# A change to a kernel

A Trainium2 kernel in raw Bass. Each change is traced through the code before it is run; then its result is given, and at the end why.

## The inputs

From the reference program:

~~~python
kernel_name = 'mk_adj_resnorm_d2_adj_r2_647bff'
_drawn_inputs = setup_inputs
def setup_inputs(seed: int=0):
    np.random.seed(seed)
    _w = jnp.asarray
    def _rec_inputs():
        import jax
        import jax.numpy as jnp
        _gk = jax.random.key(seed)
        x = -0.0002928 + 1 * jax.random.normal(jax.random.fold_in(_gk, 1), (2048, 512), jnp.float32)
        _w = (1.0 + jnp.arange(2048, dtype=jnp.float32)) ** (-0.5)
        _w = _w / _w.mean()
        _pij = jnp.clip(0.0078125 * _w[:, None] * _w[None, :], 0.0, 1.0)
        _a = jax.random.uniform(jax.random.fold_in(_gk, 2), (2048, 2048)) < _pij
        _af = _a.astype(jnp.float32)
        adj = _af
        return (x, adj)
    x, adj = _rec_inputs()
    def _L0_gnn_setup():
        import jax, jax.numpy as jnp
        import numpy as np
        N = 2048
        D_IN = 512
        H = 16
        DH = D_IN // H
        ALPHA = 0.2
        MASK_VAL = -65500.0
        key = jax.random.key(seed)
        ks = jax.random.split(key, 7)
        x = jax.random.normal(ks[0], (N, D_IN), dtype=jnp.float32)
        adj = jax.random.randint(ks[1], (N, N), 0, 2).astype(jnp.float32)
        s = 1.0 / np.sqrt(D_IN)
        W_seq = jax.random.normal(ks[2], (D_IN, D_IN), dtype=jnp.float32) * s
        a1 = jax.random.normal(ks[3], (DH,), dtype=jnp.float32) / np.sqrt(DH)
        a2 = jax.random.normal(ks[4], (DH,), dtype=jnp.float32) / np.sqrt(DH)
        W_out = jax.random.normal(ks[5], (D_IN, D_IN), dtype=jnp.float32) * s
        b_out = jax.random.normal(ks[6], (D_IN,), dtype=jnp.float32) * 0.01
        return {'x': x, 'adj': adj, 'W_seq': W_seq, 'a1': a1, 'a2': a2, 'W_out': W_out, 'b_out': b_out}
    _L0_gnn_all = _L0_gnn_setup()
    _L0_gnn_in = {k: v for k, v in _L0_gnn_all.items() if k in ('W_seq', 'a1', 'a2', 'W_out', 'b_out')}
    del _L0_gnn_all
    def _L1_gnn_setup():
        import jax, jax.numpy as jnp
        import numpy as np
        N = 4096
        D = 512
        def adjacent_mat(adj):
            adj = adj + jnp.eye(adj.shape[0], dtype=adj.dtype)
            deg = jnp.sum(adj, axis=1)
            dinv = jnp.where(deg > 0, deg ** (-0.5), 0.0).astype(adj.dtype)
            return dinv[:, None] * adj * dinv[None, :]
        key = jax.random.key(seed)
        k1, k2 = jax.random.split(key)
        x = jax.random.normal(k1, (N, D), dtype=jnp.float32)
        Coefficient2 = 1e-08 * jnp.ones((N, N), dtype=jnp.float32)
        A = jax.random.uniform(k2, (N, N), dtype=jnp.float32)
        return {'x': x, 'Coefficient2': Coefficient2, 'A': A}
    _L1_gnn_all = _L1_gnn_setup()
    _L1_gnn_in = {k: v for k, v in _L1_gnn_all.items() if k in ()}
    del _L1_gnn_all
    return {'x': x, 'adj': adj, 'L0_gnn_W_seq': _L0_gnn_in['W_seq'], 'L0_gnn_a1': _L0_gnn_in['a1'], 'L0_gnn_a2': _L0_gnn_in['a2'], 'L0_gnn_W_out': _L0_gnn_in['W_out'], 'L0_gnn_b_out': _L0_gnn_in['b_out']}
def setup_inputs(seed=0):
    import zlib
    import numpy as np
    out = dict(_drawn_inputs(seed))
    spreads = {}
    factors = {}
    for name, (base, spread) in spreads.items():
        noise = np.random.default_rng([zlib.crc32(name.encode()), seed]).standard_normal(out[name].shape)
        drawn = base * np.exp(spread * noise) if base else spread * noise
        out[name] = jnp.asarray(drawn.astype(out[name].dtype))
    for name, factor in factors.items():
        out[name] = (out[name] * factor).astype(out[name].dtype)
    return out
~~~

## The kernel

This version passes the check below. Parts that the changes do not touch are left out, as marked.

~~~python
import numpy as np
import concourse.bass as bass
from concourse import mybir
from contextlib import ExitStack
def gat_then_normalised_adjacency(nc, x, adj, w_seq, a1, a2, w_out, b_out, out, s1_rows, nonempty_row):
    f32, bf16, f16 = mybir.dt.float32, mybir.dt.bfloat16, mybir.dt.float16
    ALU, ACT, AX = mybir.AluOpType, mybir.ActivationFunctionType, mybir.AxisListType
    P = 128
    N, D = x.shape
    NT = N // P
    H = 16
    DH = D // H
    DV = DH + 1
    KC = D // P
# ... lines 15 to 17 left out
    SPLIT = 2.0 ** 11
    UNSPLIT = 1.0 / SPLIT
    TOP = 2.0 ** 14
    XS = 2.0 ** 9
    ZS = 2.0 ** 4
# ... lines 23 to 31 left out
    assert (2 * NV) % NZ == 0 and (2 * NT) % NG == 0
    ctx = ExitStack()
    with ctx:
        def sb(name, shape, dt):
            return ctx.enter_context(nc.sbuf_tensor(name, shape, dt))
        def sem(name):
            return ctx.enter_context(nc.semaphore(name))
        MT = sb("MT", [P, NT, N], bf16)
        SEQ = sb("SEQ", [P, NT, H, DV], f32)
        X1 = SEQ[:, :, :, :].rearrange("p t h d -> p t (h d)")
        RG = sb("RG", [P, 8192], f32)
# ... lines 43 to 45 left out
        RZ = sb("RZ", [P, 8192], f32)
# ... lines 47 to 56 left out
        hT, xr, vv, ee = wk[:, 0], wk[:, 1], wk[:, 2], wk[:, 3]
        wk2 = RZ[:, 6144:8192].rearrange("p (b u d) -> p b u d", b=2, u=2)
        rr, v2x = wk2[:, 0], wk2[:, 1]
        PNB = 2 * NT * 6 * DV
        RP = sb("RP", [P, 3 * NT * P], f32)
        assert PNB // 2 + NT * 5 * DV <= 3 * NT * P
        PN = RP[:, 0:PNB // 2].bitcast(f16).rearrange("p (u t c d) -> p u t c d", u=2, t=NT, c=6)
        o = PNB // 2
        T = RP[:, o:o + NT * 2 * DV].rearrange("p (t e d) -> p t e d", t=NT, e=2)
# ... lines 66 to 69 left out
        APN = RP[:, 0:2 * NT * P].rearrange("p (u t i) -> p u t i", u=2, t=NT)
        S2P = RP[:, 2 * NT * P:3 * NT * P].bitcast(bf16).rearrange("p (u t i) -> p u t i", u=2, t=NT)
        W5 = sb("W5", [P, 4, D], f32)
        WAtmp = W5[:, :, :].rearrange("p k (h d) -> p (k h) d", d=DH)
        BB = W5[:, 0, :]
        HC = W5[:, 2:4, :]
        s1T = W5[0:H, :, :].rearrange("p k d -> p (k d)")
# ... lines 77 to 86 stand in the diff
        red = sb("red", [P, 2, H], f32)
        KB = sb("KB", [P, 2, NT], f32)
        RS = sb("RS", [P, 2], f32)
        ROW = sb("ROW", [P, NT], f32)
        EMP = sb("EMP", [P, NT], f32)
        DINV = sb("DINV", [P, NT], f32)
        DSX = sb("DSX", [P, NT], f32)
        DSZ = sb("DSZ", [P, NT], f32)
        DSL = sb("DSL", [P, NT], f32)
        NEr = sb("NEr", [NT, P], bf16)
        RD = sb("RD", [P, NT], f32)
        AV = sb("AV", [P, 2, DH], f32)
        WA = sb("WA", [P, KC, 2 * H], f32)
        bst = sb("bst", [P, 2, 6], f32)
        mv = sb("mv", [P, 2, 2], f32)
        vps = sb("vps", [P, 2], f32)
        rstd = sb("rstd", [P, 2], f32)
        mhalf = sb("mhalf", [P, NT], f32)
        RMAX = bass.bass_isa.ReduceOp.max
        pb = [ctx.enter_context(nc.psum_tensor(f"bank{i}", [P, 512], f32)) for i in range(8)]
        consts = sem("consts")
# ... lines 108 to 113 left out
        wa_done = sem("wa_done")
        seq_ps = sem("seq_ps")
        s_ps = sem("s_ps")
        seq_sb = sem("seq_sb")
        s_sb = sem("s_sb")
        adjb_done = sem("adjb_done")
        mask_done = sem("mask_done")
        col_ps = sem("col_ps")
        mtA_ps = sem("mtA_ps")
        mtB_ps = sem("mtB_ps")
        mtA_sb = sem("mtA_sb")
        mtB_sb = sem("mtB_sb")
# ... lines 126 to 131 stand in the diff
        s1T_sb = sem("s1T_sb")
        s1_stored = sem("s1_stored")
        texp_in = sem("texp_in")
        texp_out = sem("texp_out")
        tabs_done = sem("tabs_done")
        ne_sb = sem("ne_sb")
        ne_stored = sem("ne_stored")
        ne_in = sem("ne_in")
# ... lines 140 to 153 left out
        deg_done = sem("deg_done")
        pow_done = sem("pow_done")
        row_done = sem("row_done")
        dscale = sem("dscale")
        wout_in = sem("wout_in")
        bb_in = sem("bb_in")
        xr_in = [sem(f"xr_in{u}") for u in range(2)]
# ... lines 161 to 168 stand in the diff
        v2x_done = sem("v2x_done")
        xh_done = sem("xh_done")
        xl_done = sem("xl_done")
        ap_in = [sem(f"ap_in{u}") for u in range(2)]
        s2_done = sem("s2_done")
        y_ps = sem("y_ps")
# ... lines 175 to 179 left out
        o2_ps = sem("o2_ps")
        ol_done = sem("ol_done")
        var2_done = sem("var2_done")
        rstd2_done = sem("rstd2_done")
        ov_done = sem("ov_done")
        out_ready = sem("out_ready")
        out_st = [sem(f"out_st{u}") for u in range(2)]
        class Steps:
            def __init__(self, s):
                self.s, self.n = s, 0
            def mark(self, ins):
                ins.then_inc(self.s, 1)
                self.n = self.n + 1
            def wait(self, eng):
                eng.wait_ge(self.s, self.n)
            def enter(self, i, start, per):
                self.base, self.start, self.per = self.n, start, per
                self.n = i * per + (self.base - start * per)
            def leave(self, end):
                self.n = self.base + (end - self.start) * self.per
        block = ctx.enter_context(nc.Block())
        DS = bass.ds
        def sums(b, n):
            return pb[b][:, 0:n * 4 * DV].rearrange("p (i e l d) -> p i e l d", i=n, e=2, l=2)
        @block.sync
        def _(sp):
            sp.dma_start(WS, w_seq.rearrange("(k p) d -> p k d", p=P)).then_inc(wseq_in, 16)
            for i, a in enumerate((a1, a2)):
                sp.dma_start(AV[:, i, :], a.rearrange("(o d) -> o d", o=1).broadcast_to([P, DH])).then_inc(a_in, 16)
            def load_x(t, u):
                sp.dma_start(xs[:, u, :], x[DS(t * P, P), :]).then_inc(x_in[u], 16)
            def load_adj(t, u):
                sp.dma_start(adj_f[:, u, :], adj[DS(t * P, P), :]).then_inc(adj_in[u], 16)
# ... lines 213 to 215 left out
            with sp.Fori(1, NT // 2) as p:
# ... lines 217 to 227 left out
            def load_s1(h, u):
                sp.dma_start(S1B[:, u, :], s1_rows[DS(h, 1), :].broadcast_to([P, N])).then_inc(s1b_in[u], 16)
# ... lines 230 to 233 left out
            sp.dma_start(NEB[:, :], nonempty_row.rearrange("(o n) -> o n", o=1).broadcast_to([P, N])).then_inc(ne_in, 16)
            with sp.Fori(1, H // 2) as p:
# ... lines 236 to 243 left out
            sp.dma_start(BB, b_out.rearrange("(o d) -> o d", o=1).broadcast_to([P, D])).then_inc(bb_in, 16)
            def load_xr(t, u):
                sp.dma_start(xr[:, u, :], x[DS(t * P, P), :]).then_inc(xr_in[u], 16)
            def load_ap(t, u):
                sp.dma_start(APN[:, u, :, :],
                             adj.rearrange("(t p) i -> p t i", p=P)[:, :, DS(t * P, P)]).then_inc(ap_in[u], 16)
# ... lines 250 to 256 left out
            with sp.Fori(1, NT // 2) as p:
                for u in range(2):
                    t = p * 2 + u
                    sp.wait_ge(var_done, t - 1)
                    load_xr(t, u)
            with sp.Fori(1, NT // 2) as p:
                for u in range(2):
                    t = p * 2 + u
                    sp.wait_ge(s2_done, t - 1)
                    load_ap(t, u)
            with sp.Fori(0, NT // 2) as p:
                for u in range(2):
                    t = p * 2 + u
                    sp.wait_ge(out_ready, t + 1)
                    sp.dma_start(out[DS(t * P, P), :], yw[:, u, :]).then_inc(out_st[u], 16)
            for u in range(2):
                sp.wait_ge(out_st[u], 16 * (NT // 2))
        @block.gpsimd
        def _(gp):
# ... lines 276 to 293 stand in the diff
                if not first:
                    gp.wait_ge(g_used, h * NT + (NG - NT))
                    gp.wait_ge(z_ready, h * NV - NV)
                    gp.wait_ge(g_ready, h * NT - NT)
                gp.tensor_copy(KB[:, u, :], S2[:, DS(h, 1), :].rearrange("p o t -> p (o t)")).then_inc(kb_ready, 1)
                seq_h = SEQ[:, :, DS(h, 1), :].rearrange("p t o d -> p t (o d)")
                for e, tab in enumerate((EE, FF)):
                    w = tab[:, DS(h, 1), :].rearrange("p o t -> p (o t)").unsqueeze(2).broadcast_to([P, NT, DV])
                    gp.tensor_tensor(V2[:, :, e, :], seq_h, w, ALU.mult).then_inc(v2_ready, 1)
            def combine(h, first=False):
                gp.wait_ge(bank_free, h * NB + 2 * NB)
                for e, tab in enumerate((AA, BBT)):
                    w = tab[:, DS(h, 1), :].rearrange("p o t -> p (o t)").unsqueeze(2).broadcast_to([P, NT, DV])
                    own.mark(gp.tensor_tensor(T[:, :, e, :], T[:, :, e, :], w, ALU.mult))
                own.wait(gp)
                if not first:
                    gp.wait_ge(hid_done, h)
                gp.tensor_tensor(ND[:, :, :], T[:, :, 0, :], T[:, :, 1, :], ALU.add).then_inc(comb_ready, 1)
# ... lines 312 to 317 stand in the diff
            with gp.Fori(1, H // 2 - 1) as p:
                own.enter(p, 1, own_per)
                for u in range(2):
                    prep(p * 2 + (u + 1), 1 - u)
                    combine(p * 2 + (u - 1))
                own.leave(H // 2 - 1)
            prep(H - 1, 1)
# ... lines 325 to 351 stand in the diff
                    last = mm(pb[4][:, 0:2 * H], xT[:, u, k * P:(k + 1) * P], WA[:, k, :], start=(k == 0), stop=(k == KC - 1))
                last.then_inc(s_ps, 1)
            def mask_tiles(t, u, banks_used=True):
                pe.wait_ge(adjb_done, t + 1)
                for j in range(NT):
                    last = mm(pb[7][:, j:j + 1], adj_b[:, u, j * P:(j + 1) * P], ones[:, 0:1], start=False, stop=True,
# ... lines 358 to 360 left out
                for half, (ps, evacuated, bank) in enumerate(((mtA_ps, mtA_sb, 5), (mtB_ps, mtB_sb, 6))):
                    if banks_used:
                        pe.wait_ge(evacuated, t)
                    bk = pb[bank][:, :].bitcast(bf16)
                    for jj in range(HALF):
                        j = half * HALF + jj
                        last = tr(bk[:, jj * P:(jj + 1) * P], mask_b[:, u, j * P:(j + 1) * P], idb[:, :])
                    last.then_inc(ps, 1)
# ... lines 369 to 376 stand in the diff
            x_transpose(2, 0)
            mask_tiles(1, 1)
            with pe.Fori(1, NT // 2 - 1) as p:
                for u in range(2):
                    t = p * 2 + u
                    seq_product(t, u)
                    x_transpose(t + 1, 1 - u)
                    mask_tiles(t, u)
            seq_product(NT - 2, 0)
            x_transpose(NT - 1, 1)
            mask_tiles(NT - 2, 0)
            seq_product(NT - 1, 1)
            mask_tiles(NT - 1, 1)
            pe.wait_ge(s_sb, NT)
            pe.wait_ge(seq_sb, NT)
            for t in range(NT):
                last = tr(pb[t // 4][0:H, (t % 4) * P:(t % 4 + 1) * P], S1[:, :, t], idf[:, :])
                if t % 4 == 3:
                    last.then_inc(s1T_ps, 1)
            tr(pb[4][0:NT, 0:P], EMP[:, :], idf[:, :]).then_inc(ne_ps, 1)
# ... lines 397 to 401 left out
            with pe.Fori(0, H // 2) as p:
                for u in range(2):
                    h = p * 2 + u
                    pe.wait_ge(pn_ready, h + 1)
                    for j in range(NT):
                        s = (u * NT + j) % NG
                        pe.wait_ge(g_ready, h * NT + (j + 1))
                        for i in range(NT):
# ... lines 410 to 412 left out
                            mm(pb[bank][:, c:c + 4 * DV], G[:, s, i * P:(i + 1) * P],
                               PN[:, u, j, 0:4, :].rearrange("p c d -> p (c d)"),
                               start=(j == 0 and i % IB == 0), stop=(j == NT - 1), skip_group_check=True)
                            last = mm(pb[bank][:, c + 2 * DV:c + 4 * DV], MT[:, j, i * P:(i + 1) * P],
# ... lines 417 to 420 left out
            pe.wait_ge(wout_in, 16)
            def hid_transpose(t, u):
                for k in range(KC):
                    last = tr(pb[u][:, k * P:(k + 1) * P], HC[:, u, k * P:(k + 1) * P], idf[:, :])
                last.then_inc(hT_ps, 1)
# ... lines 426 to 432 stand in the diff
            def hid_wait(t):
                pe.wait_ge(hc_done, t + 1)
            for t in range(2):
                hid_wait(t)
                hid_transpose(t, t)
# ... lines 438 to 441 left out
            with pe.Fori(1, NT // 2 - 1) as p:
# ... lines 443 to 450 left out
            def product(t, u, free, free_at, ready, moving, done, each=None):
                if free is not None:
                    pe.wait_ge(free, free_at)
                pe.wait_ge(ready, t + 1)
                for j in range(NT):
                    if each is not None:
                        pe.wait_ge(each, j + 1)
                    for l in range(2):
                        last = mm(pb[4 + 2 * u + l][:, :], S2P[:, u, j, :], moving[:, l, j, :],
                                  start=(j == 0), stop=(j == NT - 1))
                last.then_inc(done, 1)
            product(0, 0, bank_free, (H + 1) * NB, s2_done, XH, y_ps, each=xl_done)
            product(1, 1, None, 0, s2_done, XH, y_ps)
            with pe.Fori(1, NT // 2) as p:
                for u in range(2):
                    t = p * 2 + u
                    product(t, u, yv_done, t - 1, s2_done, XH, y_ps)
            product(0, 0, yv_done, NT - 1, pan_done, ZH, o2_ps, each=zl_done)
            product(1, 1, yv_done, NT, pan_done, ZH, o2_ps)
            with pe.Fori(1, NT // 2) as p:
                for u in range(2):
                    t = p * 2 + u
                    product(t, u, ov_done, t - 1, pan_done, ZH, o2_ps)
# ... lines 474 to 496 stand in the diff
            sc.wait_ge(texp_in, 1)
            A(FF, EE, ACT.Exp, scale=SLOPE).then_inc(act, 1)
            A(AA, AA, ACT.Exp, scale=1.0 - SLOPE).then_inc(act, 1)
            A(BBT, BBT, ACT.Exp, scale=SLOPE - 1.0).then_inc(act, 1)
            sc.wait_ge(act, 3)
            A(EE, EE, ACT.Exp).then_inc(texp_out, 1)
            def low_sums(h, first=False):
                sc.wait_ge(g_used, h * NT + (NT + NG))
                if not first:
                    sc.wait_ge(comb_ready, h)
                for b in range(NB):
                    n = min(IB, NT - b * IB)
                    A(T[:, b * IB:b * IB + n, :, :], sums(b, n)[:, :, :, 1, :], ACT.Copy, scale=UNSPLIT).then_inc(lo_out, 1)
            def high_operands(h, u):
                sc.wait_ge(v2_ready, h * 2 + 2)
                A(PN[:, u, :, 0:5:4, :], V2[:, :, :, :], ACT.Copy, scale=UNSPLIT).then_inc(hi_ready, 1)
            def att_head(h, u, lows=2, first=False, last=False):
                sc.wait_ge(s1b_in[u], (h - u) * 8 + 16)
                sc.wait_ge(kb_ready, h + 1)
                for j in range(NT):
                    if j in ACTZ:
                        n = ACTZ.index(j)
                        if n >= NZ:
                            sc.wait_ge(g_ready, h * NT + (ACTZ[n - NZ] + 1))
                        elif not first:
                            sc.wait_ge(g_ready, h * NT + (ACTZ[n - NZ] + 1 - NT))
                        A(Z[:, (u * NV + n) % NZ, :], S1B[:, u, :], ACT.Relu, bias=KB[:, u, j:j + 1], scale=-1.0).then_inc(z_ready, 1)
# ... lines 524 to 527 left out
            sc.wait_ge(mtA_ps, NT)
            sc.wait_ge(mtB_ps, NT)
# ... lines 530 to 532 left out
            with sc.Fori(1, H // 2 - 1) as p:
# ... lines 534 to 538 left out
            def move_hT(t, u, fresh=False):
                sc.wait_ge(hT_ps, t + 1)
                if not fresh:
                    sc.wait_ge(o_ps, t - 1)
                A(hT[:, u, :], pb[u][:, :], ACT.Copy).then_inc(hT_sb, 1)
            def copy_hid(t, u, fresh=False):
                if not fresh:
                    sc.wait_ge(hT_ps, t - 1)
# ... lines 547 to 554 stand in the diff
            sc.wait_ge(g_ready, H * NT)
            sc.wait_ge(hid_done, H)
            sc.wait_ge(g_used, H * NT + NG)
            copy_hid(0, 0, True)
            copy_hid(1, 1, True)
# ... lines 560 to 583 stand in the diff
                    sc.wait_ge(yv_done, t - 1)
                A(lw[:, u, :], pb[5 + 2 * u][:, :], ACT.Copy, scale=DSL[:, DS(t, 1)]).then_inc(yl_done, 1)
            def high_z(t, u):
                sc.wait_ge(yv_done, t + 1)
                A(ZH[:, 0, DS(t, 1), :].rearrange("p o d -> p (o d)"), yw[:, u, :], ACT.Copy, scale=UNSPLIT).then_inc(zh_done, 1)
            sc.wait_ge(xl_done, NT)
# ... lines 590 to 592 left out
            with sc.Fori(1, NT // 2) as p:
# ... lines 594 to 596 left out
            def low_o(t, u, free, free_at):
                sc.wait_ge(o2_ps, t + 1)
                sc.wait_ge(free, free_at)
                A(lw[:, u, :], pb[5 + 2 * u][:, :], ACT.Copy, scale=UNSPLIT / ZS).then_inc(ol_done, 1)
            for u in range(2):
                low_o(u, u, yv_done, NT)
            with sc.Fori(1, NT // 2) as p:
# ... lines 604 to 606 left out
        def _(ve):
# ... lines 608 to 611 left out
            ws_v = WS.rearrange("p k (h d) -> p (k h) d", d=DH)
            for i in range(2):
                own.mark(V.tensor_tensor(WAtmp, ws_v, AV[:, i, :].unsqueeze(1).broadcast_to([P, KC * H, DH]), ALU.mult))
                own.wait(ve)
                own.mark(V.tensor_reduce(WA[:, :, i * H:(i + 1) * H], WAtmp, AX.X, ALU.add))
                own.wait(ve)
            V.memset(KB[:, :, :], 0.0).then_inc(wa_done, 1)
            def move_xT(t, u, fresh=False):
                ve.wait_ge(xT_ps, t + 1)
                if not fresh:
                    ve.wait_ge(s_ps, t - 1)
                V.tensor_copy(xT[:, u, :], pb[u][:, :]).then_inc(xT_sb, 1)
            def prologue_tile(t, u, fresh=False, more=True, more_fresh=False):
                ve.wait_ge(adjb_done, t + 1)
                own.mark(V.tensor_scalar(EMP[:, DS(t, 1)], RS[:, u:u + 1], 0.0, None, ALU.is_equal))
                V.tensor_copy(ROW[:, DS(t, 1)], RS[:, u:u + 1]).then_inc(row_done, 1)
                own.wait(ve)
                if not fresh:
                    ve.wait_ge(mtB_ps, t - 1)
                V.tensor_scalar(mask_b[:, u, :], adj_b[:, u, :], EMP[:, DS(t, 1)], None, ALU.max).then_inc(mask_done, 1)
                ve.wait_ge(s_ps, t + 1)
                V.tensor_copy(TAB[:, 0:2, :, DS(t, 1)].rearrange("p e h o -> p e (h o)"),
# ... lines 634 to 639 stand in the diff
            move_xT(0, 0, True)
            prologue_tile(0, 0, fresh=True, more_fresh=True)
            prologue_tile(1, 1, fresh=True)
            with ve.Fori(1, NT // 2 - 1) as p:
                own.enter(p, 1, 2)
                for u in range(2):
                    prologue_tile(p * 2 + u, u)
# ... lines 647 to 655 stand in the diff
            V.tensor_scalar(NEr[:, :], pb[4][0:NT, 0:P], -1.0, 1.0, ALU.mult, ALU.add).then_inc(ne_sb, 1)
            ve.wait_ge(col_ps, NT)
            ve.wait_ge(row_done, NT)
            own.mark(V.tensor_tensor(ROW[:, :], pb[7][:, 0:NT], ROW[:, :], ALU.add))
            own.wait(ve)
            own.mark(V.tensor_scalar(ROW[:, :], ROW[:, :], 0.5, 1.0, ALU.mult, ALU.add))
            own.wait(ve)
            V.tensor_scalar(DINV[:, :], ROW[:, :], 1e-30, None, ALU.max).then_inc(deg_done, 1)
            ve.wait_ge(allred, 2)
            c2b = C2[:, :].unsqueeze(2).broadcast_to([P, H, NT])
            own.mark(V.tensor_scalar(VM[:, :], VM[:, :], 1e-30, None, ALU.max))
            own.mark(V.tensor_tensor(EE, S2, c2b, ALU.subtract))
            own.mark(V.tensor_tensor(AA, S1, c2b, ALU.add))
            own.wait(ve)
            own.mark(V.tensor_scalar(BBT, AA, 0.0, None, ALU.max))
            own.wait(ve)
            own.mark(V.tensor_scalar(AA, AA, 0.0, None, ALU.min))
            own.wait(ve)
            V.tensor_scalar(S2, S2, BIG, None, ALU.mult).then_inc(texp_in, 1)
            own.mark(V.tensor_copy(SEQ[:, :, :, DH], VM[:, :].unsqueeze(1).broadcast_to([P, NT, H])))
            own.mark(V.reciprocal(RV[:, :], VM[:, :]))
            own.wait(ve)
            own.mark(V.tensor_scalar(RV[:, :], RV[:, :], TOP * SPLIT, None, ALU.mult))
            own.wait(ve)
            rvb = RV[:, :].unsqueeze(2).broadcast_to([P, H, NT])
            ve.wait_ge(texp_out, 1)
            own.mark(V.tensor_tensor(EE, EE, rvb, ALU.mult))
# ... lines 683 to 695 stand in the diff
                own.mark(V.scalar_tensor_tensor(PN[:, u, :, 5, :], PN[:, u, :, 4, :], -SPLIT, V2[:, :, 1, :], ALU.mult, ALU.add))
                own.wait(ve)
                V.tensor_scalar(PN[:, u, :, 2:4, :].rearrange("p t c d -> p t (c d)"),
                                PN[:, u, :, 4:6, :].rearrange("p t c d -> p t (c d)"), -1.0, None, ALU.mult).then_inc(pn_ready, 1)
            def high_sums(h):
                for b in range(NB):
                    n = min(IB, NT - b * IB)
                    ve.wait_ge(lo_out, h * NB + (b + 1))
                    V.tensor_tensor(T[:, b * IB:b * IB + n, :, :], sums(b, n)[:, :, :, 0, :], T[:, b * IB:b * IB + n, :, :],
                                    ALU.add).then_inc(bank_free, 1)
            def hidden_head(h):
                ve.wait_ge(comb_ready, h + 1)
                own.mark(V.reciprocal(RD[:, :], ND[:, :, DH]))
                own.wait(ve)
                V.scalar_tensor_tensor(SEQ[:, :, DS(h, 1), 0:DH].rearrange("p t o d -> p t (o d)"), ND[:, :, 0:DH],
                                       VM[:, DS(h, 1)], RD[:, :].unsqueeze(2).broadcast_to([P, NT, DH]),
                                       ALU.mult, ALU.mult).then_inc(hid_done, 1)
            def att_head(h, u, first=False, last=False):
                ve.wait_ge(s1b_in[u], (h - u) * 8 + 16)
                ve.wait_ge(kb_ready, h + 1)
                for j in range(NT):
                    s = (u * NT + j) % NG
                    ve.wait_ge(g_used, h * NT + (j + 1))
                    if j in ACTZ:
                        n = ACTZ.index(j)
                        ve.wait_ge(z_ready, h * NV + (n + 1))
                        V.tensor_tensor(G[:, s, :], Z[:, (u * NV + n) % NZ, :], MT[:, j, :], ALU.min).then_inc(g_ready, 1)
                    else:
                        V.scalar_tensor_tensor(G[:, s, :], S1B[:, u, :], KB[:, u, j:j + 1], MT[:, j, :],
                                               ALU.is_lt, ALU.mult).then_inc(g_ready, 1)
# ... lines 726 to 728 left out
                        low_operands(h + 1, 1 - u)
                    if j == AT_HID and not first:
                        hidden_head(h - 1)
            ve.wait_ge(adjb_done, NT)
            low_operands(0, 0)
# ... lines 734 to 739 stand in the diff
                    att_head(p * 2 + u, u)
                own.leave(H // 2 - 1)
            att_head(H - 2, 0)
            att_head(H - 1, 1, last=True)
            high_sums(H - 1)
            hidden_head(H - 1)
            ve.wait_ge(bb_in, 16)
            def norm_stats(src, u, done, between):
                own.mark(V.bn_stats(bst[:, u, :], src))
                own.wait(ve)
                between()
                own.mark(V.bn_aggr(mv[:, u, :], bst[:, u, :]))
                own.wait(ve)
# ... lines 753 to 771 stand in the diff
                ve.wait_ge(rstd_done, t + 1)
                ve.wait_ge(hc_done, t + 1)
                x1 = X1[:, DS(t, 1), 0:D].rearrange("p o d -> p (o d)")
                own.mark(V.tensor_scalar(x1, rr[:, u, :], mv[:, u, 0:1], rstd[:, u:u + 1], ALU.subtract, ALU.mult))
                own.wait(ve)
                V.tensor_scalar(v2x[:, u, :], x1, DSX[:, DS(t, 1)], None, ALU.mult).then_inc(v2x_done, 1)
            def first_layer(t, u, n=None):
                if n is None or n < NT:
                    add_bias(t, u)
                if n is None or 3 <= n:
                    low_x(t - 3, 1 - u)
                def before():
                    if n is None or 2 <= n < NT + 2:
                        normalise(t - 2, u)
                if n is None or 1 <= n <= NT:
                    elu_and_add(t - 1, 1 - u, before)
                else:
                    before()
            for t in range(4):
                first_layer(t, t % 2, t)
            with ve.Fori(2, NT // 2) as p:
                own.enter(p, 2, 12)
                for u in range(2):
                    first_layer(p * 2 + u, u)
                own.leave(NT // 2)
            for t in range(NT, NT + 3):
                first_layer(t, t % 2, t)
            def restore_and_add(t, u, fresh=False):
                mt = MT[:, :, DS(t * P, P)]
                own.mark(V.tensor_tensor(mt, mt, NEB[:, DS(t * P, P)].unsqueeze(1).broadcast_to([P, NT, P]), ALU.mult))
                own.wait(ve)
                ve.wait_ge(ap_in[u], (t - u) * 8 + 16)
                if not fresh:
                    ve.wait_ge(y_ps, t - 1)
# ... lines 806 to 812 stand in the diff
                    ve.wait_ge(zl_done, t - 1)
                V.scalar_tensor_tensor(yw[:, u, :], pb[4 + 2 * u][:, :], DSZ[:, DS(t, 1)], lw[:, u, :],
                                       ALU.mult, ALU.add).then_inc(yv_done, 1)
            def low_z(t, u):
                ve.wait_ge(zh_done, t + 1)
                zt = lambda l: ZH[:, l, DS(t, 1), :].rearrange("p o d -> p (o d)")
                V.scalar_tensor_tensor(zt(1), zt(0), -SPLIT, yw[:, u, :], ALU.mult, ALU.add).then_inc(zl_done, 1)
            def copy_panel(t, u, free, free_at):
# ... lines 821 to 827 stand in the diff
                low_z(t, t)
                restore_and_add(t + 2, t)
            with ve.Fori(1, NT // 2 - 1) as p:
                own.enter(p, 1, 4)
                for u in range(2):
# ... lines 833 to 835 left out
                    restore_and_add(t + 2, u)
# ... lines 837 to 843 left out
            def o_sum(t, u, between, fresh=False):
                ve.wait_ge(ol_done, t + 1)
                if not fresh:
                    ve.wait_ge(out_st[u], (t - u) * 8)
                own.mark(V.scalar_tensor_tensor(yw[:, u, :], pb[4 + 2 * u][:, :], 1.0 / ZS, lw[:, u, :], ALU.mult, ALU.add))
                own.wait(ve)
                V.tensor_tensor(yw[:, u, :], yw[:, u, :], X1[:, DS(t, 1), 0:D].rearrange("p o d -> p (o d)"), ALU.add).then_inc(ov_done, 1)
                ve.wait_ge(ov_done, t + 1)
                norm_stats(yw[:, u, :], u, var2_done, between)
            def o_norm(t, u):
                ve.wait_ge(rstd2_done, t + 1)
                V.tensor_scalar(yw[:, u, :], yw[:, u, :], mv[:, u, 0:1], rstd[:, u:u + 1], ALU.subtract, ALU.mult).then_inc(out_ready, 1)
# ... lines 856 to 858 left out
            with ve.Fori(1, NT // 2 - 1) as p:
                own.enter(p, 1, 6)
# ... lines 861 to 889 left out
~~~

## The check

Each version is built for the chip and then run in the instruction-level simulator with its race detector on. The run must end, and the outputs must be finite and agree with the reference within bounds. A version can fail by a data race, a semaphore race, a deadlock, NaN or inf, wrong values, a read of memory that it has not written, or a refusal by the build. The simulator fills memory that was never written with NaN and refuses most reads of bytes that still belong to an earlier tile. The race detector takes semaphore waits and drains, with what follows from them, as order. Queue order serves between TensorE's matmuls and transposes, except in the row-tile case below; on another engine it does not order a compute instruction's write after an earlier compute instruction's read, whatever the distance. It also counts as data races, when nothing orders them, two engines on one PSUM bank and 32-partition quadrant, reads included; two matmuls from different row tiles of one tiling mode into one bank and quadrant; and two Pool instructions in which different Q7 cores both read or both write the same 16 partitions, the cores being counted from each operand's start partition. A wait on an engine's compute instruction covers its earlier compute instructions. Most reads of SBUF or PSUM bytes last written under another tensor's name are refused, padding included.

## Change 1, to the kernel above

~~~diff
--- before.py
+++ after.py
@@ -77,10 +77,13 @@
         lw, yw = W5[:, 0:2, :], W5[:, 2:4, :]
         idf = sb("idf", [P, P], f32)
         idb = sb("idb", [P, P], bf16)
+        id2 = sb("id2", [P, P], bf16)
+        mone = sb("mone", [P, 1], f32)
         ones = sb("ones", [P, NT], bf16)
         NEB = sb("NEB", [P, N], bf16)
         TAB = sb("TAB", [P, 6, H, NT], f32)
         S1, S2, EE, FF, AA, BBT = (TAB[:, i] for i in range(6))
+        VMT = T[:, :, 0, 0:H]
         VM = sb("VM", [P, H], f32)
         C2 = sb("C2", [P, H], f32)
         RV = sb("RV", [P, H], f32)
@@ -126,6 +129,7 @@
         dve = sem("dve_step")
         pool = sem("pool_step")
         act = sem("act_step")
+        vm_done = sem("vm_done")
         red_done = sem("red_done")
         allred = sem("allred")
         s1T_ps = sem("s1T_ps")
@@ -161,8 +165,8 @@
         hT_ps = sem("hT_ps")
         hT_sb = sem("hT_sb")
         o_ps = sem("o_ps")
-        v_done = sem("v_done")
-        mn_done = sem("mn_done")
+        xm_done = sem("xm_done")
+        v_added = sem("v_added")
         ex_done = sem("ex_done")
         var_done = sem("var_done")
         rstd_done = sem("rstd_done")
@@ -276,18 +280,18 @@
             own = Steps(pool)
             own.mark(gp.memset(idf[:, :], 0.0))
             own.mark(gp.memset(idb[:, :], 0.0))
+            own.mark(gp.memset(id2[:, :], 0.0))
+            own.mark(gp.memset(mone[:, :], -1.0))
             gp.memset(ones[:, :], 1.0).then_inc(consts, 1)
             gp.memset(MT[:, 0, 0:P], 0.0).then_inc(consts, 1)
             gp.memset(mhalf[:, :], -0.5).then_inc(consts, 1)
             own.wait(gp)
-            for m in (idf, idb):
-                gp.affine_select(out=m[:, :], in_=m[:, :], compare_op=ALU.not_equal, fill=1.0, base=0,
+            for m, one in ((idf, 1.0), (idb, 1.0), (id2, 2.0)):
+                gp.affine_select(out=m[:, :], in_=m[:, :], compare_op=ALU.not_equal, fill=one, base=0,
                                  pattern=[[-1, P]], channel_multiplier=1).then_inc(consts, 1)
             gp.wait_ge(red_done, 2)
             gp.partition_all_reduce(VM[:, :], red[:, 0, :], P, RMAX).then_inc(allred, 1)
             gp.partition_all_reduce(C2[:, :], red[:, 1, :], P, RMAX).then_inc(allred, 1)
-            gp.wait_ge(deg_done, 1)
-            gp.tensor_tensor(DINV[:, :], DINV[:, :], mhalf[:, :], ALU.pow).then_inc(pow_done, 1)
             def prep(h, u, first=False):
                 if not (first and u == 0):
                     gp.wait_ge(pn_ready, h)
@@ -312,6 +316,8 @@
             gp.wait_ge(tabs_done, 1)
             prep(0, 0, True)
             prep(1, 1, True)
+            gp.wait_ge(deg_done, 1)
+            gp.tensor_tensor(DINV[:, :], DINV[:, :], mhalf[:, :], ALU.pow).then_inc(pow_done, 1)
             prep(2, 0)
             combine(0, True)
             own_per = 4
@@ -325,27 +331,49 @@
             combine(H - 3)
             combine(H - 2)
             combine(H - 1)
-            for ready, done in ((var_done, rstd_done), (var2_done, rstd2_done)):
-                with gp.Fori(0, NT // 2) as p:
-                    for u in range(2):
-                        gp.wait_ge(ready, p * 2 + (u + 1))
-                        gp.tensor_tensor(rstd[:, u:u + 1], vps[:, u:u + 1], mhalf[:, 0:1], ALU.pow).then_inc(done, 1)
+            def rstd_of(t, u, ready, done):
+                gp.wait_ge(ready, t + 1)
+                gp.tensor_tensor(rstd[:, u:u + 1], vps[:, u:u + 1], mhalf[:, 0:1], ALU.pow).then_inc(done, 1)
+            def x_minus_1(t, u):
+                gp.wait_ge(xr_in[u], (t - u) * 8 + 16)
+                gp.tensor_tensor(xr[:, u, :], xr[:, u, :], mone[:, :].broadcast_to([P, D]), ALU.add).then_inc(xm_done, 1)
+            x_minus_1(0, 0)
+            x_minus_1(1, 1)
+            gp.wait_ge(ne_in, 16)
+            own.mark(gp.tensor_tensor(MT[:, :, 0:P], MT[:, :, 0:P], NEB[:, 0:P].unsqueeze(1).broadcast_to([P, NT, P]), ALU.mult))
+            gp.wait_ge(ap_in[0], 16)
+            own.wait(gp)
+            own.mark(gp.tensor_tensor(S2P[:, 0, :, :], APN[:, 0, :, :], MT[:, :, 0:P], ALU.add))
+            own.wait(gp)
+            gp.tensor_tensor(S2P[:, 0, 0, :], S2P[:, 0, 0, :], id2[:, :], ALU.add).then_inc(s2_done, 1)
+            rstd_of(0, 0, var_done, rstd_done)
+            rstd_of(1, 1, var_done, rstd_done)
+            with gp.Fori(1, NT // 2) as p:
+                for u in range(2):
+                    x_minus_1(p * 2 + u, u)
+                    rstd_of(p * 2 + u, u, var_done, rstd_done)
+            with gp.Fori(0, NT // 2) as p:
+                for u in range(2):
+                    rstd_of(p * 2 + u, u, var2_done, rstd2_done)
         @block.tensor
         def _(pe):
             mm, tr = nc.tensor.matmul, nc.tensor.transpose
-            pe.wait_ge(consts, 5)
+            pe.wait_ge(consts, 6)
             def x_transpose(t, u):
                 pe.wait_ge(x_in[u], (t - u) * 8 + 16)
                 for k in range(KC):
                     last = tr(pb[u][:, k * P:(k + 1) * P], xs[:, u, k * P:(k + 1) * P], idf[:, :])
                 last.then_inc(xT_ps, 1)
-            def seq_product(t, u, bank_used=True, bank4_used=True):
+            def seq_product(t, u, bank_used=True, bank4_used=True, wa=False):
                 pe.wait_ge(xT_sb, t + 1)
                 if bank_used:
                     pe.wait_ge(seq_sb, t - 1)
+                    pe.wait_ge(vm_done, t - 1)
                 for k in range(KC):
                     last = mm(pb[2 + u][:, :], xT[:, u, k * P:(k + 1) * P], WS[:, k, :], start=(k == 0), stop=(k == KC - 1))
                 last.then_inc(seq_ps, 1)
+                if wa:
+                    pe.wait_ge(wa_done, 1)
                 if bank4_used:
                     pe.wait_ge(s_sb, t)
                 for k in range(KC):
@@ -369,8 +397,7 @@
             mm(pb[7][:, 0:NT], MT[:, 0, 0:P], ones[:, :], start=True, stop=True, skip_group_check=True)
             x_transpose(0, 0)
             pe.wait_ge(wseq_in, 16)
-            pe.wait_ge(wa_done, 1)
-            seq_product(0, 0, False, False)
+            seq_product(0, 0, False, False, wa=True)
             x_transpose(1, 1)
             mask_tiles(0, 0, False)
             seq_product(1, 1, False)
@@ -426,7 +453,7 @@
             def out_product(t, u, bank_used=True):
                 pe.wait_ge(hT_sb, t + 1)
                 if bank_used:
-                    pe.wait_ge(mn_done, t - 1)
+                    pe.wait_ge(v_added, t - 1)
                 for k in range(KC):
                     last = mm(pb[2 + u][:, :], hT[:, u, k * P:(k + 1) * P], WO[:, k, :], start=(k == 0), stop=(k == KC - 1))
                 last.then_inc(o_ps, 1)
@@ -474,23 +501,27 @@
         @block.scalar
         def _(sc):
             A = nc.scalar.activation
-            def prologue_tile(t, u, fresh=False):
+            def cast_adj(t, u, fresh=False):
                 sc.wait_ge(adj_in[u], (t - u) * 8 + 16)
                 if not fresh:
                     sc.wait_ge(col_ps, t - 1)
                     sc.wait_ge(mask_done, t - 1)
                 A(adj_b[:, u, :], adj_f[:, u, :], ACT.Copy, accum_out=RS[:, u:u + 1]).then_inc(adjb_done, 1)
+            def evacuate(t, u):
                 sc.wait_ge(seq_ps, t + 1)
                 A(SEQ[:, DS(t, 1), :, 0:DH].rearrange("p o h d -> p (o h) d"),
                   pb[2 + u][:, :].rearrange("p (h d) -> p h d", d=DH), ACT.Copy).then_inc(seq_sb, 1)
                 sc.wait_ge(mtA_ps, t + 1)
                 A(MT[:, 0:HALF, DS(t * P, P)],
                   pb[5][:, :].bitcast(bf16).rearrange("p (j i) -> p j i", i=P), ACT.Copy).then_inc(mtA_sb, 1)
-            prologue_tile(0, 0, True)
-            prologue_tile(1, 1, True)
+            cast_adj(0, 0, True)
+            cast_adj(1, 1, True)
+            evacuate(0, 0)
             with sc.Fori(1, NT // 2) as p:
                 for u in range(2):
-                    prologue_tile(p * 2 + u, u)
+                    cast_adj(p * 2 + u, u)
+                    evacuate(p * 2 + (u - 1), 1 - u)
+            evacuate(NT - 1, 1)
             for k in range(KC):
                 sc.wait_ge(s1T_ps, k + 1)
                 A(s1T[:, k * 512:(k + 1) * 512], pb[k][0:H, :], ACT.Copy, scale=-BIG).then_inc(s1T_sb, 1)
@@ -547,8 +578,8 @@
                 A(HC[:, u, :].rearrange("p (h d) -> p h d", d=DH),
                   SEQ[:, DS(t, 1), :, 0:DH].rearrange("p o h d -> p (o h) d"), ACT.Copy).then_inc(hc_done, 1)
             def elu_exp(t, u):
-                sc.wait_ge(mn_done, t + 1)
-                A(ee[:, u, :], ee[:, u, :], ACT.Exp).then_inc(ex_done, 1)
+                sc.wait_ge(v_added, t + 1)
+                A(ee[:, u, :], vv[:, u, :], ACT.Exp).then_inc(ex_done, 1)
             def high_x(t, u):
                 sc.wait_ge(v2x_done, t + 1)
                 A(XH[:, 0, DS(t, 1), :].rearrange("p o d -> p (o d)"), v2x[:, u, :], ACT.Copy, scale=UNSPLIT).then_inc(xh_done, 1)
@@ -560,24 +591,24 @@
             move_hT(0, 0, True)
             copy_hid(2, 0)
             move_hT(1, 1, True)
+            def first_layer(t, u, n=None):
+                if n is None or n < NT - 1:
+                    move_hT(t + 1, 1 - u)
+                if n is None or n < NT - 2:
+                    copy_hid(t + 2, u)
+                if n is None or n < NT:
+                    elu_exp(t, u)
+                if n is None or n >= 2:
+                    high_x(t - 2, u)
+            sc.wait_ge(hT_ps, 2)
+            copy_hid(3, 1)
             elu_exp(0, 0)
+            first_layer(1, 1, 1)
             with sc.Fori(1, NT // 2 - 1) as p:
                 for u in range(2):
-                    t = p * 2 + u
-                    copy_hid(t + 1, 1 - u)
-                    move_hT(t, u)
-                    elu_exp(t - 1, 1 - u)
-                    high_x(t - 2, u)
-            copy_hid(NT - 1, 1)
-            move_hT(NT - 2, 0)
-            elu_exp(NT - 3, 1)
-            high_x(NT - 4, 0)
-            move_hT(NT - 1, 1)
-            elu_exp(NT - 2, 0)
-            high_x(NT - 3, 1)
-            elu_exp(NT - 1, 1)
-            high_x(NT - 2, 0)
-            high_x(NT - 1, 1)
+                    first_layer(p * 2 + u, u)
+            for t in range(NT - 2, NT + 2):
+                first_layer(t, t % 2, t)
             def low_y(t, u, fresh=False):
                 sc.wait_ge(y_ps, t + 1)
                 if not fresh:
@@ -634,6 +665,10 @@
                               pb[4][:, 0:2 * H].rearrange("p (e h) -> p e h", e=2)).then_inc(s_sb, 1)
                 if more:
                     move_xT(t + 1, 1 - u, more_fresh)
+                ve.wait_ge(seq_ps, t + 1)
+                V.tensor_reduce(VMT[:, DS(t, 1), :].rearrange("p o h -> p (o h)"),
+                                pb[2 + u][:, :].rearrange("p (h d) -> p h d", d=DH), AX.X, ALU.max,
+                                apply_absolute_value=True).then_inc(vm_done, 1)
                 ve.wait_ge(mtB_ps, t + 1)
                 V.tensor_copy(MT[:, HALF:NT, DS(t * P, P)],
                               pb[6][:, :].bitcast(bf16).rearrange("p (j i) -> p j i", i=P)).then_inc(mtB_sb, 1)
@@ -647,9 +682,8 @@
                 own.leave(NT // 2 - 1)
             prologue_tile(NT - 2, 0)
             prologue_tile(NT - 1, 1, more=False)
-            ve.wait_ge(seq_sb, NT)
-            V.tensor_reduce(red[:, 0, :], SEQ[:, :, :, 0:DH].rearrange("p t h d -> p h t d"), AX.XY, ALU.max,
-                            apply_absolute_value=True).then_inc(red_done, 1)
+            ve.wait_ge(vm_done, NT)
+            V.tensor_reduce(red[:, 0, :], VMT.rearrange("p t h -> p h t"), AX.X, ALU.max).then_inc(red_done, 1)
             ve.wait_ge(s_sb, NT)
             V.tensor_reduce(red[:, 1, :], S2, AX.X, ALU.max).then_inc(red_done, 1)
             ve.wait_ge(ne_ps, 1)
@@ -683,13 +717,6 @@
             own.mark(V.tensor_tensor(FF, FF, rvb, ALU.mult))
             own.wait(ve)
             V.memset(RD[:, :], 1.0).then_inc(tabs_done, 1)
-            ve.wait_ge(pow_done, 1)
-            own.mark(V.scalar_tensor_tensor(DINV[:, :], ROW[:, :], 0.0, DINV[:, :], ALU.is_gt, ALU.mult))
-            own.wait(ve)
-            V.tensor_scalar(DSX[:, :], DINV[:, :], XS * SPLIT, None, ALU.mult).then_inc(dscale, 1)
-            V.tensor_scalar(DSZ[:, :], DINV[:, :], 0.5 / XS * ZS * SPLIT, None, ALU.mult).then_inc(dscale, 1)
-            V.tensor_scalar(DSL[:, :], DINV[:, :], 0.5 / XS * ZS, None, ALU.mult).then_inc(dscale, 1)
-            ve.wait_ge(dscale, 3)
             def low_operands(h, u):
                 ve.wait_ge(hi_ready, h + 1)
                 own.mark(V.scalar_tensor_tensor(PN[:, u, :, 1, :], PN[:, u, :, 0, :], -SPLIT, V2[:, :, 0, :], ALU.mult, ALU.add))
@@ -734,6 +761,13 @@
             ve.sem_inc(bank_free, NB)
             att_head(0, 0, first=True)
             att_head(1, 1)
+            ve.wait_ge(pow_done, 1)
+            own.mark(V.scalar_tensor_tensor(DINV[:, :], ROW[:, :], 0.0, DINV[:, :], ALU.is_gt, ALU.mult))
+            own.wait(ve)
+            V.tensor_scalar(DSX[:, :], DINV[:, :], XS * SPLIT, None, ALU.mult).then_inc(dscale, 1)
+            V.tensor_scalar(DSZ[:, :], DINV[:, :], 0.5 / XS * ZS * SPLIT, None, ALU.mult).then_inc(dscale, 1)
+            V.tensor_scalar(DSL[:, :], DINV[:, :], 0.5 / XS * ZS, None, ALU.mult).then_inc(dscale, 1)
+            ve.wait_ge(dscale, 3)
             with ve.Fori(1, H // 2 - 1) as p:
                 own.enter(p, 1, 6)
                 for u in range(2):
@@ -753,19 +787,17 @@
                 V.tensor_scalar(vps[:, u:u + 1], mv[:, u, 1:2], EPS, None, ALU.add).then_inc(done, 1)
             def add_bias(t, u):
                 ve.wait_ge(o_ps, t + 1)
-                own.mark(V.tensor_tensor(vv[:, u, :], pb[2 + u][:, :], BB, ALU.add))
-                own.wait(ve)
-                V.tensor_scalar(ee[:, u, :], vv[:, u, :], 0.0, None, ALU.min).then_inc(mn_done, 1)
+                V.tensor_tensor(vv[:, u, :], pb[2 + u][:, :], BB, ALU.add).then_inc(v_added, 1)
             def low_x(t, u):
                 ve.wait_ge(xh_done, t + 1)
                 xt = lambda l: XH[:, l, DS(t, 1), :].rearrange("p o d -> p (o d)")
                 V.scalar_tensor_tensor(xt(1), xt(0), -SPLIT, v2x[:, u, :], ALU.mult, ALU.add).then_inc(xl_done, 1)
             def elu_and_add(t, u, between):
+                ve.wait_ge(xm_done, t + 1)
+                own.mark(V.scalar_tensor_tensor(rr[:, u, :], vv[:, u, :], 0.0, xr[:, u, :], ALU.max, ALU.add))
+                own.wait(ve)
                 ve.wait_ge(ex_done, t + 1)
-                own.mark(V.scalar_tensor_tensor(rr[:, u, :], vv[:, u, :], 0.0, ee[:, u, :], ALU.max, ALU.add))
-                own.wait(ve)
-                ve.wait_ge(xr_in[u], (t - u) * 8 + 16)
-                own.mark(V.scalar_tensor_tensor(rr[:, u, :], rr[:, u, :], -1.0, xr[:, u, :], ALU.add, ALU.add))
+                own.mark(V.scalar_tensor_tensor(rr[:, u, :], ee[:, u, :], 1.0, rr[:, u, :], ALU.min, ALU.add))
                 own.wait(ve)
                 norm_stats(rr[:, u, :], u, var_done, between)
             def normalise(t, u):
@@ -806,7 +838,7 @@
                 own.mark(V.tensor_tensor(S2P[:, u, :, :], APN[:, u, :, :], mt, ALU.add))
                 own.wait(ve)
                 diag = S2P[:, u, DS(t, 1), :].rearrange("p o i -> p (o i)")
-                V.scalar_tensor_tensor(diag, idb[:, :], 2.0, diag, ALU.mult, ALU.add).then_inc(s2_done, 1)
+                V.tensor_tensor(diag, diag, id2[:, :], ALU.add).then_inc(s2_done, 1)
             def z_sum(t, u, fresh=False):
                 ve.wait_ge(yl_done, t + 1)
                 if not fresh:
@@ -821,7 +853,6 @@
                 ve.wait_ge(free, free_at)
                 V.tensor_copy(S2P[:, u, :, :], MT[:, :, DS(t * P, P)]).then_inc(pan_done, 1)
             ve.wait_ge(ne_in, 16)
-            restore_and_add(0, 0, True)
             restore_and_add(1, 1, True)
             for t in range(2):
                 z_sum(t, t, True)
~~~

### Trace

1. The hunks, in order.
 - New SBUF tensors `id2`, `mone`. `VMT = T[:, :, 0, 0:H]` is a view of RP.
 - Semaphores: `vm_done`, `xm_done`, `v_added` added; `v_done`, `mn_done` removed.
 - Pool constants: two more memsets, and a third `affine_select`, so `consts` grows by one. The DINV pow moves below `prep(1, 1, True)`.
 - Pool tail: `rstd_of`, `x_minus_1` on `xr`, and panel 0 of S2P.
 - PE: `consts` 6; `seq_product` gains a `vm_done` wait and a later `wa_done`; `out_product` waits `v_added`.
 - ACT: `prologue_tile` splits into `cast_adj` and `evacuate`. `elu_exp` reads `vv`. The first-layer order changes.
 - DVE: a `tensor_reduce` from `pb[2 + u]` into VMT; `red` is taken from VMT; DINV scaling moves; `add_bias`, `elu_and_add` and the diagonal add change; `restore_and_add(0, 0, True)` is gone.

2. `consts`: three memsets increment it (`ones`, MT corner, `mhalf`), and the loop over `idf`, `idb`, `id2` gives three more. The total is 6, which `pe.wait_ge(consts, 6)` demands. `own.wait(gp)` covers the four marked memsets before the selects. `id2` and `mone` are written under their own names on Pool.

3. VMT sizes: T is [P, 16, 2, 33], so `[:, :, 0, 0:16]` is [P, 16, 16]. Each tile writes one row of 16, and the final reduce rearranges to `p h t` and leaves [P, 16], matching `red[:, 0, :]`. `ve.wait_ge(vm_done, NT)` precedes it. The first later writers of T are `low_sums` on ACT, behind `g_used` and therefore behind DVE's attention work. The maximum over tiles of per-tile absolute maxima equals the old XY maximum. Values hold.

4. PSUM banks 2 and 3 in the prologue. After `seq_product(t)` two engines now read the same bank. ACT: `sc.wait_ge(seq_ps, t + 1)`, then the Copy from `pb[2 + u][:, :]`, then `seq_sb`. DVE: `ve.wait_ge(seq_ps, t + 1)`, then `V.tensor_reduce(... pb[2 + u][:, :] ...)`, then `vm_done`. Does anything order one read against the other?
 - t = 0, bank 2. DVE before its reduce waits `adjb_done` 1, `s_ps` 1, `xT_ps` 2 inside `move_xT(1, 1, True)`, and `seq_ps` 1. ACT's queue is `cast_adj(0)`, `cast_adj(1)`, `evacuate(0)`; `adjb_done` 1 comes from the first of these, before the evacuation. `s_ps` 1 and `xT_ps` 2 come from PE, whose `seq_product(0, 0, False, False, wa=True)` waits on nothing ACT does after `seq_ps`.
 - The other direction, t = 0: ACT before `evacuate(0)`'s Copy waits on `adj_in` and `seq_ps` 1. Neither carries `vm_done`.
 - Middle trip, t = 4, bank 2. ACT reaches `evacuate(4)` after `cast_adj(5)`, which waits `col_ps` 4 and `mask_done` 4; `mask_done` 4 is DVE's tile 3, ahead of the tile-4 reduce. DVE's tile 4 waits `adjb_done` 5, that is `cast_adj(4)`, queued before `evacuate(3)`. `mtB_ps` 3, `s_ps` 5 and `xT_ps` 6 come from PE. `seq_product(4)` waits `seq_sb` 3, while `evacuate(4)` supplies count 5. Nothing crosses.
 - Last, t = 15, bank 3: `move_xT` is absent (`more=False`), so there are fewer waits still. `evacuate(NT - 1, 1)` waits `seq_ps` 16, and so does DVE.
 Both reads are released by the same increment, over all 128 partitions of one bank. The Trainium skill's PSUM page states that two engines on one bank and quadrant at once collide, reads against reads included. The added PE wait, `pe.wait_ge(vm_done, t - 1)`, orders both reads before the next matmul into the bank but not against each other. Before the change DVE took its maximum from SEQ in SBUF after `seq_sb` NT, so only ACT read these banks here. This is an unordered pair on every tile.

5. Banks 5 and 6, by comparison: ACT copies `pb[5]`, DVE copies `pb[6]`, each with its own semaphore; the change leaves that separation intact.

6. `wa_done` moved inside `seq_product(0)`: the first product needs only `WS` and `xT`, and `WA` is read after the wait. DVE's `V.memset(KB...)` incrementing `wa_done` precedes `move_xT(0)` on its queue, so no cycle arises.

7. ACT split, deadlock: `cast_adj(2)` waits `col_ps` 1 and `mask_done` 1. DVE's tile 0 mask needs `adjb_done` 1 only, and PE's column sums of tile 0 follow `x_transpose(1, 1)`. `mask_tiles(0)` skips the bank waits. `evacuate(1)` follows, feeding `seq_sb` 2 for `seq_product(3)`. Progress holds.

8. `s2_done` now has two incrementing engines. Could `product(0)`'s wait for 1 be met by DVE's tile 1? Pool increments for panel 0, then issues `rstd_of(0, ...)`. DVE's `normalise` waits `rstd_done`, and a wait on that covers Pool's earlier instructions. `restore_and_add(1, 1, True)` comes after `first_layer`, so DVE's increment follows Pool's.

9. Pool's writes of `MT[:, :, 0:P]`: `combine(H - 1)` waits `bank_free`, which stands behind `lo_out` and the final `g_used`, so attention readers have finished. S2P overlaps T, V2 and ND in RP. Whether DVE's last read of ND in `hidden_head(H - 1)` precedes Pool's panel write depends on the `load_ap` waits in lines 250 to 256, which are left out.

10. ELU algebra: max(v,0) + (x − 1) + min(exp(v), 1) equals ELU(v) + x. Exp of moderate positive v stays finite. The diagonal still gains 2 through `id2`.

11. Weighing: counts, shapes and arithmetic hold. The two unordered reads of banks 2 and 3 by ACT and DVE appear at tile 0 and recur on every tile, with no semaphore path either way, and the detector counts reads against reads. The forecast is a PSUM bank race in the prologue.

Verdict before the run: it fails with a data race (chance of passing: 4 in 100).

### Result

The version failed with a data race.

~~~text
PsumBankConflict: PSUM bank conflict (core 0): DVE READ(bank2) and the earlier Activation READ(bank2) both use PSUM bank 2, partitions 0-31, and nothing orders them: the earlier instruction is Activation instruction #3 and engine DVE is only synchronized with Activation instructions through #1.
Prior Instruction I-2490 : ACT Activation wait:S[seq_ps]>=1 out=[dt.float32@SEQ_set:[[8448, 128], [33, 16], [1, 32]]] in=[dt.float32@bank2_set:[[512, 128], [1, 512]], 0, 1, 0] func=ActivationFunctionType.Copy  update:S[seq_sb]++1
Current Instruction I-3071 : DVE TensorReduce wait:S[seq_ps]>=1 out=[dt.float32@RP_set+3168:[[6144, 128], [1, 16]]] in=[dt.float32@bank2_set:[[512, 128], [32, 16], [1, 32]]] op=AluOpType.max axis=AxisListType.X apply_absolute_value=True  update:S[vm_done]++1
~~~

## Trying a fix

Step 4 found this: Activation instruction #3 is `evacuate(0, 0)`'s Copy, DVE I-3071 the reduce, both on bank 2. The repair needs one order. Making ACT wait for `vm_done` also protects bank 3 from the `s1T` transposes, which wait only for `seq_sb`.

~~~diff
--- before.py
+++ after.py
@@ -510,4 +510,5 @@
             def evacuate(t, u):
                 sc.wait_ge(seq_ps, t + 1)
+                sc.wait_ge(vm_done, t + 1)
                 A(SEQ[:, DS(t, 1), :, 0:DH].rearrange("p o h d -> p (o h) d"),
                   pb[2 + u][:, :].rearrange("p (h d) -> p h d", d=DH), ACT.Copy).then_inc(seq_sb, 1)
@@ -601,6 +602,4 @@
                 if n is None or n >= 2:
                     high_x(t - 2, u)
-            sc.wait_ge(hT_ps, 2)
-            copy_hid(3, 1)
             elu_exp(0, 0)
             first_layer(1, 1, 1)
@@ -794,4 +793,5 @@
                 V.scalar_tensor_tensor(xt(1), xt(0), -SPLIT, v2x[:, u, :], ALU.mult, ALU.add).then_inc(xl_done, 1)
             def elu_and_add(t, u, between):
+                ve.wait_ge(v_added, t + 1)
                 ve.wait_ge(xm_done, t + 1)
                 own.mark(V.scalar_tensor_tensor(rr[:, u, :], vv[:, u, :], 0.0, xr[:, u, :], ALU.max, ALU.add))
@@ -823,5 +823,5 @@
                 first_layer(t, t % 2, t)
             with ve.Fori(2, NT // 2) as p:
-                own.enter(p, 2, 12)
+                own.enter(p, 2, 10)
                 for u in range(2):
                     first_layer(p * 2 + u, u)
~~~

DVE's tile-t reduce never needs `evacuate(t)`, so the new wait closes no cycle. Three hidden faults are mended too: `copy_hid(3, 1)` ran twice, once inside `first_layer(1, 1, 1)`; `add_bias` lost its mark, so a trip makes 10 steps, not 12; tile 0's `vv` was read with no wait after its write. The main remaining risk is the left-out waits before the first panel load, on which Pool's panel 0 write depends. Chance of passing: 77 in 100.

The patched version passed the check.

The run confirms a cure in the simulator; the patched version was not run on a chip. Not "only for `seq_sb`": the transposes follow `pe.wait_ge(s_sb, NT)` too, but before the patch neither count covered tile 15's reduce of bank 3. The patch gives up overlapping the two reads and makes PE's `vm_done` wait redundant. DVE waiting for `seq_sb` would need another PE wait. No extra hunk is proven alone.

## Why change 1 failed

The deciding rule, in the check and in the Trainium skill's PSUM page, is that two engines on one bank and 32-partition quadrant conflict when nothing orders them, reads included. The kernel before the change took its maximum from SEQ after `seq_sb` NT, so only ACT evacuated these banks there. A chip would be harmed when the reads overlap, as their common release invites: the page measures ScalarE-read with VectorE-read raising `PSUM_COLLISION`, with mostly wrong data.

The trace in hindsight. The forecast was right, and step 4 decided it. Its sentence that the added PE wait "orders both reads before the next matmul into the bank" is false: `vm_done` covers DVE's read alone, the older `seq_sb` wait covers ACT's, and no `vm_done` wait stands before the transposes that follow tile 15.

Step 11 is false in "counts, shapes and arithmetic hold". `own.enter(p, 2, 12)` is stale: `add_bias` lost its mark, so each `first_layer` makes 5 and a trip makes 10. At p = 3 the waits would ask for 2 more than DVE has made, a hang (not run). `copy_hid(3, 1)` is also issued twice, giving `hc_done` 17 increments for 16 tiles. The trace named neither; the patched version mends both.

Step 10 checked only algebra; for t = 0 nothing orders `add_bias` before the read of `vv`, likely a race (not run alone). Step 9 leaned on left-out lines; the patched version keeps Pool's panel write and passed, so the check found no fault there.

To carry over. When a reduction is moved from an SBUF copy to the PSUM bank and quadrant that another engine evacuates, look for a wait, or a chain of waits, ordering the two reads against each other; a wait that only guards the next matmul is not enough. When a marked instruction is removed inside a loop, recount the per-trip constant.
